# A change to a kernel

A Trainium2 kernel in Tile for eight cores. Each change is traced through the code before it is run; then its result is given, and at the end why.

## The inputs

From the reference program:

~~~python
kernel_name = 'mk_decoder_preln_d1_seqx_r4_e17f54'
~~~

The reference program's inputs, by name, type and shape, before any split over the cores:

~~~text
x: bfloat16 [4, 512, 512]
ctx_2048: bfloat16 [4, 512, 512]
L0_attn_wq: bfloat16 [512, 2048]
L0_attn_wk: bfloat16 [512, 512]
L0_attn_wv: bfloat16 [512, 512]
L0_attn_wo: bfloat16 [2048, 512]
L0_ffn_Wg: bfloat16 [512, 8]
L0_ffn_W1: bfloat16 [8, 512, 704]
L0_ffn_W3: bfloat16 [8, 512, 704]
L0_ffn_W2: bfloat16 [8, 704, 512]
L0_ffn_sw1: bfloat16 [512, 704]
L0_ffn_sw3: bfloat16 [512, 704]
L0_ffn_sw2: bfloat16 [704, 512]
~~~

## The kernel

This version passes the check below. Lines that stand in the diff are not repeated here, as marked.

~~~python
import numpy as np
import ml_dtypes
import concourse.bass as bass
# ... lines 4 to 10 stand in the diff
AF = mybir.ActivationFunctionType
ALU = mybir.AluOpType
AX = mybir.AxisListType
POOL = mybir.EngineType.Pool
GRP = [list(range(8))]
# ... lines 16 to 22 stand in the diff
    return {
        "x": (b, None, None),
        "ctx_2048": (b, None, None),
        "L0_attn_wq": (None, "hbm"),
        "L0_attn_wk": (None, "hbm"),
        "L0_attn_wv": (None, "hbm"),
        "L0_attn_wo": ("hbm", None),
        "L0_ffn_W1": (a, None, None),
        "L0_ffn_W3": (a, None, None),
        "L0_ffn_W2": (a, None, None),
    }
def _rope_table():
    pos = np.arange(512, dtype=np.float32)
    fr = (10000.0 ** (-np.arange(0, 64, 2, dtype=np.float32) / 64)).astype(np.float32)
    th = np.outer(fr, pos).astype(np.float32)
    cs = np.stack([np.cos(th), np.sin(th)], 1)
    return np.tile(cs, (4, 1, 1)).astype(ml_dtypes.bfloat16)
def kernel(tc, ins, outs):
    nc = tc.nc
    V, S, G, T, SP = nc.vector, nc.scalar, nc.gpsimd, nc.tensor, nc.sync
    pid = nc.partition_id(engines=[mybir.EngineType.DVE])
    par = pid % 2
    with (
        tc.sbuf_pool(name="cst", bufs=1) as cst,
        tc.sbuf_pool(name="big", bufs=1) as big,
        tc.sbuf_pool(name="wrk", bufs=2) as wrk,
        tc.sbuf_pool(name="sml", bufs=4) as sml,
        tc.psum_pool(name="psA", bufs=2) as psA,
        tc.psum_pool(name="psB", bufs=2) as psB,
        tc.psum_pool(name="psC", bufs=2) as psC,
        tc.tile_pool(name="drm", bufs=1, space=bass.MemoryType.DRAM) as drm,
    ):
        xt = big.tile([128, 4, 512], BF, name="xt")
        xsrc = ins["x"][0].rearrange("(n p) d -> p n d", p=128)
        for t in range(4):
            SP.dma_start(out=xt[:, t], in_=xsrc[:, t])
        wk = big.tile([128, 4, 256], BF, name="wk")
# ... lines 60 to 77 stand in the diff
            w3 = big.tile([128, 4, 704], BF, name=nm + "3")
            SP.dma_start(out=w3[:], in_=a3.rearrange("(n p) d -> p n d", p=128))
            w2 = big.tile([128, 6, 512], BF, name=nm + "2")
            SP.dma_start(out=w2[:, 0:4], in_=a2[0:512].rearrange("(n p) d -> p n d", p=128))
            SP.dma_start(out=w2[0:96, 4:6], in_=a2[512:704].rearrange("(n p) d -> p n d", p=96))
# ... lines 83 to 139 stand in the diff
                for k in range(4):
                    T.matmul(ps[:, hf], lhsT=lhs(k, hf), rhs=xnT[:, k], start=(k == 0), stop=(k == 3))
            ab = wrk.tile([128, 2, 512], BF, name="ab")
            S.copy(ab[:], ps[:])
            c = wrk.tile([128, 2, 512], BF, name="rc")
            s = wrk.tile([128, 2, 512], BF, name="rsn")
            V.tensor_mul(c[:], ab[:], cs[:, 0:1].to_broadcast([128, 2, 512]))
            V.tensor_mul(s[:], ab[:], cs[:, 1:2].to_broadcast([128, 2, 512]))
            V.tensor_sub(outA, c[:, 0], s[:, 1])
# ... lines 149 to 171 stand in the diff
        cps = psC.tile([16, 128], F32, name="mm")
        T.transpose(cps[:], ca[:], identf[:])
        cm = cst.tile([16, 1], F32, name="cm")
        V.tensor_reduce(cm[:], cps[:], axis=AX.X, op=ALU.max)
        cmb = cst.tile([16, 128], F32, name="cmb")
        V.tensor_copy(cmb[:], cm[:].to_broadcast([16, 128]))
# ... lines 178 to 406 stand in the diff
            G.indirect_dma_start(gt[:, c], None, oeall[:], bass.IndirectOffsetOnAxis(fidx[:, c:c + 1], 0))
            V.scalar_tensor_tensor(fin[:, c], gt[:, c], gk[:, c:c + 1], x2[:, c], ALU.mult, ALU.add)
        with tc.collective(replica_groups=GRP, shared_outs=[xall[0][:], xall[1][:]], sems=1, alternate_barrier_sems=True) as cc:
            (r,) = cc.sems
            inc = 0
            for c in range(2):
                inc += cc.remote_dma_broadcast_einops(xall[c][:], fin[:, c], remote_sem=r, repeat="R p f -> S p R f")
            cc.wait_inc(r, inc, acquire=[xall[0][:], xall[1][:]])
        od = outs[0][:, :, :].rearrange("b (n p) d -> p (b n) d", p=128).rearrange("p (n c) d -> c p n d", c=2)
        for c in range(2):
            for q in range(2):
                (SP, S)[q % 2].dma_start(out=od[c][:, 4 * q:4 * q + 4], in_=xall[c][:, 4 * q:4 * q + 4])
~~~

## The check

Each version is built for the chip and then run in the instruction-level simulator with its race detector on. The run must end, and the outputs must be finite and agree with the reference within bounds. A version can fail by a data race, a semaphore race, a deadlock, NaN or inf, wrong values, a read of memory that it has not written, or a refusal by the build. The simulator fills memory that was never written with NaN and refuses most reads of bytes that still belong to an earlier tile. Tile gives a tile its slot at its first write; tiles of one tag take their slots in the order in which the code first writes them, while other ready work may be reordered; a deadlock over slots is found when the kernel is built.

## Change 1, to the kernel above

~~~diff
--- before.py
+++ after.py
@@ -4,7 +4,9 @@
 from concourse import mybir
 from concourse.masks import make_identity
 from concourse.replica_groups import get_cc_xor_peer_info
+from concourse.libnrt import logical_to_physical_core_id, get_dma_mask_from_physical, CoreAddress
 F32 = mybir.dt.float32
+F8 = mybir.dt.float8e4
 BF = mybir.dt.bfloat16
 I32 = mybir.dt.int32
 U32 = mybir.dt.uint32
@@ -16,7 +18,6 @@
 PAIR = [[0, 1], [2, 3], [4, 5], [6, 7]]
 MT = [128, 128, 128, 128, 96, 96]
 MO = [0, 128, 256, 384, 512, 608]
-MAGIC = 1.5 * 2.0 ** 20
 def input_shard_spec():
     b = ("core_a", "core_b")
     a = ("core_a", "core_b", "hbm")
@@ -60,18 +61,18 @@
         SP.dma_start(out=wk[:], in_=ins["L0_attn_wk"].rearrange("(n p) d -> p n d", p=128))
         cs = cst.tile([128, 2, 512], BF, name="cs")
         SP.dma_start(out=cs[:], in_=nc.inline_tensor(_rope_table(), name="ropetab")[:])
-        wv = big.tile([128, 4, 256], BF, name="wv")
-        SP.dma_start(out=wv[:], in_=ins["L0_attn_wv"].rearrange("(n p) d -> p n d", p=128))
         wq = big.tile([128, 4, 1024], BF, name="wq", tag="wqsel")
         wqs = ins["L0_attn_wq"].rearrange("(n p) d -> p n d", p=128)
         for t in range(4):
             SP.dma_start(out=wq[:, t], in_=wqs[:, t])
+        wv = big.tile([128, 4, 256], BF, name="wv")
+        SP.dma_start(out=wv[:], in_=ins["L0_attn_wv"].rearrange("(n p) d -> p n d", p=128))
         cx = big.tile([128, 4, 512], BF, name="cx")
         SP.dma_start(out=cx[:], in_=ins["ctx_2048"][0].rearrange("(n p) d -> p n d", p=128))
         wo = big.tile([128, 8, 512], BF, name="wo")
         SP.dma_start(out=wo[:], in_=ins["L0_attn_wo"].rearrange("(n p) d -> p n d", p=128))
-        wg = cst.tile([128, 4, 8], BF, name="wg")
-        SP.dma_start(out=wg[:], in_=ins["L0_ffn_Wg"].rearrange("(n p) d -> p n d", p=128))
+        wg = cst.tile([128, 4, 16], BF, name="wg")
+        SP.dma_start(out=wg[:, :, 0:8], in_=ins["L0_ffn_Wg"].rearrange("(n p) d -> p n d", p=128))
         def load_ffn(nm, a1, a3, a2):
             w1 = big.tile([128, 4, 704], BF, name=nm + "1")
             SP.dma_start(out=w1[:], in_=a1.rearrange("(n p) d -> p n d", p=128))
@@ -83,57 +84,64 @@
             return w1, w3, w2
         sw = load_ffn("sw", ins["L0_ffn_sw1"], ins["L0_ffn_sw3"], ins["L0_ffn_sw2"])
         ew = load_ffn("ew", ins["L0_ffn_W1"][0], ins["L0_ffn_W3"][0], ins["L0_ffn_W2"][0])
+        ones = cst.tile([128, 512], BF, name="ones")
+        V.memset(ones[:], 1.0)
+        wrm = psC.tile([128, 512], F32, name="mm")
+        for _ in range(13):
+            T.matmul(wrm[:], lhsT=ones[:, 0:128], rhs=ones[:], start=True, stop=True)
+        V.memset(wg[:, :, 8:9], 1.0 / 512.0)
         ident = cst.tile([128, 128], BF, name="ident")
         make_identity(nc, ident[:])
         identf = cst.tile([128, 128], F32, name="identf")
-        V.tensor_copy(identf[:], ident[:])
-        cmask = cst.tile([128, 128], BF, name="cmask")
-        G.memset(cmask[:], 1.0)
-        G.affine_select(out=cmask[:], in_=cmask[:], compare_op=ALU.is_ge, fill=0.0, base=0,
-                        pattern=[[1, 128]], channel_multiplier=-1)
-        ustr = cst.tile([128, 128], BF, name="ustr")
-        G.memset(ustr[:], 1.0)
-        G.affine_select(out=ustr[:], in_=ustr[:], compare_op=ALU.is_gt, fill=0.0, base=0,
-                        pattern=[[1, 128]], channel_multiplier=-1)
-        ones = cst.tile([128, 128], BF, name="ones")
-        V.memset(ones[:], 1.0)
-        iot = cst.tile([128, 256], BF, name="iot")
-        G.iota(iot[:], pattern=[[1, 256]], base=1, channel_multiplier=0, allow_small_or_imprecise_dtypes=True)
         iot8 = cst.tile([128, 8], F32, name="iot8")
         G.iota(iot8[:], pattern=[[1, 8]], base=0, channel_multiplier=0, allow_small_or_imprecise_dtypes=True)
+        own1 = cst.tile([128, 1], F32, name="own1")
+        V.tensor_copy(own1[:], iot8[:, bass.ds(par, 1)])
+        own0 = cst.tile([128, 1], F32, name="own0")
+        V.tensor_scalar(own0[:], own1[:], -1.0, 1.0, ALU.mult, ALU.add)
         vx = big.tile([128, 4, 4, 65], BF, name="vx")
-        G.memset(vx[:, :, :, 64:65], 1.0)
-        def rsqrt(y, var, eps):
-            vh = sml.tile([128, 1], F32, name="vh")
+        def rsqrt(y, var, n, eps=1e-5):
+            vh = sml.tile([128, n], F32, name="vh%d" % n)
             V.tensor_scalar(vh[:], var, eps, 0.5, ALU.add, ALU.mult)
-            V.tensor_scalar(y[:].bitcast(I32), vh[:].bitcast(I32), -0.5, float(0x5F3759DF - (1 << 22)), ALU.mult, ALU.add)
+            V.tensor_scalar(y.bitcast(I32), vh[:].bitcast(I32), -0.5, float(0x5F3759DF - (1 << 22)), ALU.mult, ALU.add)
             for _ in range(2):
-                t = sml.tile([128, 1], F32, name="nt")
-                V.scalar_tensor_tensor(t[:], y[:], vh[:], y[:], ALU.mult, ALU.mult)
-                V.scalar_tensor_tensor(y[:], t[:], 1.5, y[:], ALU.subtract, ALU.mult)
-        def ln_stats(src, eps=1e-5):
+                t = sml.tile([128, n], F32, name="nt%d" % n)
+                if n == 1:
+                    V.scalar_tensor_tensor(t[:], y, vh[:], y, ALU.mult, ALU.mult)
+                else:
+                    V.tensor_tensor(t[:], y, y, ALU.mult)
+                    V.tensor_tensor(t[:], t[:], vh[:], ALU.mult)
+                V.scalar_tensor_tensor(y, t[:], 1.5, y, ALU.subtract, ALU.mult)
+            return vh
+        def ln_stats(src):
             st = sml.tile([128, 6], F32, name="st")
             V.bn_stats(st[:], src)
             mv = sml.tile([128, 2], F32, name="mv")
             V.bn_aggr(mv[:], st[:])
-            rs = sml.tile([128, 1], F32, name="rs")
-            rsqrt(rs, mv[:, 1:2], eps)
-            return mv, rs
-        def fp8_round(y, eng):
-            m = wrk.tile([128, 512], F32, name="f8m")
-            eng.tensor_single_scalar(m[:].bitcast(I32), y.bitcast(I32), 0x7F800000, ALU.bitwise_and)
-            eng.tensor_scalar(m[:], m[:], 2.0 ** -6, MAGIC, ALU.max, ALU.mult)
-            eng.tensor_tensor(y, y, m[:], ALU.add)
-            eng.tensor_tensor(y, y, m[:], ALU.subtract)
+            return mv
+        def transpose4(src, dst, d2=None):
+            tp = psC.tile([128, 4, 128], BF, name="mm")
+            for k in range(4):
+                T.transpose(tp[:, k], src[:, k * 128:(k + 1) * 128], ident[:])
+            S.copy(dst[:, 0:2], tp[:, 0:2])
+            V.tensor_copy(dst[:, 2:4], tp[:, 2:4])
         xnT = big.tile([128, 4, 512], BF, name="xnT")
+        mv4 = cst.tile([128, 4, 2], F32, name="mv4")
         for t in range(4):
-            mv, rs = ln_stats(xt[:, t])
+            st = sml.tile([128, 6], F32, name="st")
+            V.bn_stats(st[:], xt[:, t])
+            V.bn_aggr(mv4[:, t], st[:])
+        rs4 = cst.tile([128, 4], F32, name="rs4")
+        rsqrt(rs4[:], mv4[:, :, 1], 4)
+        nb4 = cst.tile([128, 4], F32, name="nb4")
+        V.scalar_tensor_tensor(nb4[:], mv4[:, :, 0], -1.0, rs4[:], ALU.mult, ALU.mult)
+        for t in range(4):
             xn = wrk.tile([128, 512], BF, name="xn")
-            V.tensor_scalar(xn[:], xt[:, t], mv[:, 0:1], rs[:], ALU.subtract, ALU.mult)
-            tp = psC.tile([128, 4, 128], BF, name="mm")
-            for k in range(4):
-                T.transpose(tp[:, k], xn[:, k * 128:(k + 1) * 128], ident[:])
-            S.copy(xnT[:, :, t * 128:(t + 1) * 128], tp[:])
+            if t % 2 == 0:
+                V.tensor_scalar(xn[:], xt[:, t], mv4[:, t, 0:1], rs4[:, t:t + 1], ALU.subtract, ALU.mult)
+            else:
+                S.activation(xn[:], xt[:, t], AF.Identity, bias=nb4[:, t:t + 1], scale=rs4[:, t:t + 1])
+            transpose4(xn[:], xnT[:, :, t * 128:(t + 1) * 128])
         def proj_rope(lhs, outA, outB):
             ps = psA.tile([128, 2, 512], F32, name="big")
             for hf in range(2):
@@ -149,23 +157,81 @@
             V.tensor_add(outB, c[:, 1], s[:, 0])
         kAB = big.tile([128, 2, 512], BF, name="kAB")
         wkp = big.tile([128, 4, 2, 128], BF, name="wkp")
-        for k in range(4):
-            V.tensor_copy(wkp[:, k].rearrange("p h (g d) -> p h g d", g=4),
-                          wk[:, k].rearrange("p (g h d) -> p h g d", g=4, h=2))
+        wk5 = wk[:].rearrange("p k (g h d) -> p k g h d", g=4, h=2)
+        for h in range(2):
+            G.tensor_copy(wkp[:, :, h].rearrange("p k (g d) -> p k g d", g=4), wk5[:, :, :, h])
         proj_rope(lambda k, hf: wkp[:, k, hf], kAB[:, 0], kAB[:, 1])
-        for t in range(4):
-            ps = psC.tile([128, 256], F32, name="mm")
-            for k in range(4):
-                T.matmul(ps[:], lhsT=xnT[:, k, t * 128:(t + 1) * 128], rhs=wv[:, k], start=(k == 0), stop=(k == 3))
-            S.copy(vx[:, t, :, 0:64], ps[:].rearrange("p (g d) -> p g d", g=4))
         qAB = big.tile([128, 2, 4, 512], BF, name="qAB")
         wqp = big.tile([128, 4, 8, 128], BF, name="wqp")
         for k in range(4):
-            eng = (V, G)[k % 2]
-            eng.tensor_copy(wqp[:, k].rearrange("p c (g d) -> p c g d", g=4),
-                            wq[:, k].rearrange("p (g c d) -> p c g d", g=4, c=8))
+            (G.tensor_copy, V.tensor_copy, G.tensor_copy, S.copy)[k](
+                wqp[:, k].rearrange("p c (g d) -> p c g d", g=4), wq[:, k].rearrange("p (g c d) -> p c g d", g=4, c=8))
         for j in range(4):
             proj_rope(lambda k, hf, j=j: wqp[:, k, 2 * j + hf], qAB[:, 0, j], qAB[:, 1, j])
+        G.memset(vx[:, :, :, 64:65], 1.0)
+        for t in range(4):
+            ps = psC.tile([128, 256], F32, name="mm")
+            for k in range(4):
+                T.matmul(ps[:], lhsT=xnT[:, k, t * 128:(t + 1) * 128], rhs=wv[:, k], start=(k == 0), stop=(k == 3))
+            S.copy(vx[:, t, :, 0:64], ps[:].rearrange("p (g d) -> p g d", g=4))
+        def attn_scores(qb):
+            pts = []
+            for kb in range(qb + 1):
+                sp = [psA.tile([128, 2, 512], F32, name="big") for _ in range(2)]
+                for gp in range(2):
+                    for hf in range(2):
+                        for g in (2 * gp, 2 * gp + 1):
+                            r = slice(32 * g, 32 * g + 32)
+                            T.matmul(sp[gp][:, g % 2], lhsT=kAB[r, hf, kb * 128:(kb + 1) * 128],
+                                     rhs=qAB[r, hf, :, qb * 128:(qb + 1) * 128], start=(hf == 0), stop=(hf == 1),
+                                     tile_position=(32 * g, 0))
+                pt = wrk.tile([128, 4, 4, 128], BF, name="pt", bufs=6)
+                for gp in range(2):
+                    sl = pt[:, 2 * gp:2 * gp + 2]
+                    S.activation(sl.rearrange("p a j q -> p (a j q)"), sp[gp][:].rearrange("p a q -> p (a q)"),
+                                 AF.Exp, scale=0.125)
+                    if kb == qb:
+                        s8 = sl.rearrange("p a j q -> p (a j) q")
+                        G.affine_select(out=s8, in_=s8, compare_op=ALU.is_ge, fill=0.0, base=0,
+                                        pattern=[[0, 8], [1, 128]], channel_multiplier=-1)
+                pts.append(pt)
+            return pts
+        def attn_out(qb, pts):
+            o = wrk.tile([128, 16, 64], BF, name="o")
+            for g in range(4):
+                pv = psB.tile([128, 4, 65], F32, name="pv")
+                for j in range(4):
+                    for kb in range(qb + 1):
+                        T.matmul(pv[:, j], lhsT=pts[kb][:, g, j], rhs=vx[:, kb, g], start=(kb == 0), stop=(kb == qb))
+                rc = sml.tile([128, 4], F32, name="rcp")
+                V.reciprocal(rc[:], pv[:, :, 64])
+                V.tensor_tensor(o[:, 4 * g:4 * g + 4], pv[:, :, 0:64], rc[:].unsqueeze(2).to_broadcast([128, 4, 64]), ALU.mult)
+            o2 = o[:].rearrange("p h d -> p (h d)")
+            oT = wrk.tile([128, 8, 128], BF, name="oT")
+            for hh in range(2):
+                transpose4(o2[:, 512 * hh:512 * hh + 512], oT[:, 4 * hh:4 * hh + 4])
+            ps = psC.tile([128, 512], F32, name="mm")
+            for c in range(8):
+                T.matmul(ps[:], lhsT=oT[:, c], rhs=wo[:, c], start=(c == 0), stop=(c == 7))
+            return ps
+        part = [big.tile([128, 2, 512], BF, name=f"part{i}") for i in range(2)]
+        acc = [big.tile([128, 512], F32, name=f"acc{i}") for i in range(2)]
+        def attn_fin(i, slot, ps):
+            S.copy(part[i][:, slot], ps[:])
+            if slot == 0:
+                xo = xt[:].rearrange("p a d -> p (a d)")[:, bass.ds((par * 2 + (1 - i)) * 512, 512)]
+                V.scalar_tensor_tensor(acc[i][:], ps[:], own1[:], xo, ALU.mult, ALU.add)
+            else:
+                V.scalar_tensor_tensor(acc[i][:], ps[:], own0[:], acc[i][:], ALU.mult, ALU.add)
+        p3 = attn_scores(3)
+        p1 = attn_scores(1)
+        attn_fin(0, 0, attn_out(3, p3))
+        p2 = attn_scores(2)
+        attn_fin(0, 1, attn_out(1, p1))
+        p0 = attn_scores(0)
+        attn_fin(1, 0, attn_out(2, p2))
+        attn_fin(1, 1, attn_out(0, p0))
+        V.tensor_copy(identf[:], ident[:])
         ca = cst.tile([128, 16], F32, name="ca")
         V.tensor_reduce(ca[:], cx[:].rearrange("p n (b k) -> p (n b) k", b=4), axis=AX.X, op=ALU.max,
                         apply_absolute_value=True)
@@ -178,229 +244,218 @@
         cps2 = psC.tile([128, 16], F32, name="mm")
         T.matmul(cps2[:], lhsT=cmb[:], rhs=identf[0:16, 0:16], start=True, stop=True)
         cinv = cst.tile([128, 16], F32, name="cinv")
-        V.tensor_scalar(cinv[:], cps2[:], 1e-6, 1.0 / 448.0, ALU.max, ALU.mult)
+        V.tensor_scalar(cinv[:], cps2[:], 1e-6, 1.0 / 224.0, ALU.max, ALU.mult)
         csc = cst.tile([128, 16], F32, name="csc")
         V.reciprocal(csc[:], cinv[:])
         wT = big.tile([128, 4, 512], BF, name="wT")
+        cdq = []
         for n in range(4):
-            y = wrk.tile([128, 512], F32, name="qy")
-            y3 = y[:].rearrange("p (b k) -> p b k", b=4)
-            G.tensor_tensor(y3, cx[:, n].rearrange("p (b k) -> p b k", b=4),
-                            csc[:, n * 4:n * 4 + 4].unsqueeze(2).to_broadcast([128, 4, 128]), ALU.mult)
-            fp8_round(y[:], V)
-            dq = wrk.tile([128, 512], BF, name="adq")
-            G.tensor_tensor(dq[:].rearrange("p (b k) -> p b k", b=4), y3,
+            q8 = wrk.tile([128, 4, 128], F8, name="q8c")
+            G.tensor_tensor(q8[:], cx[:, n].rearrange("p (b k) -> p b k", b=4),
+                            csc[:, n * 4:n * 4 + 4].unsqueeze(2).to_broadcast([128, 4, 128]), ALU.mult, saturate=False)
+            dq = wrk.tile([128, 512], BF, name="cdq", bufs=4)
+            G.tensor_tensor(dq[:].rearrange("p (b k) -> p b k", b=4), q8[:],
                             cinv[:, n * 4:n * 4 + 4].unsqueeze(2).to_broadcast([128, 4, 128]), ALU.mult)
-            tp = psC.tile([128, 4, 128], BF, name="mm")
-            for k in range(4):
-                T.transpose(tp[:, k], dq[:, k * 128:(k + 1) * 128], ident[:])
-            S.copy(wT[:, :, n * 128:(n + 1) * 128], tp[:])
-        def attn(qb, dst):
-            pts = []
-            for kb in range(qb + 1):
-                sp = [psA.tile([128, 2, 512], F32, name="big") for _ in range(2)]
-                for hf in range(2):
-                    for g in range(4):
-                        r = slice(32 * g, 32 * g + 32)
-                        T.matmul(sp[g // 2][:, g % 2], lhsT=kAB[r, hf, kb * 128:(kb + 1) * 128],
-                                 rhs=qAB[r, hf, :, qb * 128:(qb + 1) * 128], start=(hf == 0), stop=(hf == 1),
-                                 tile_position=(32 * g, 0))
-                pt = wrk.tile([128, 4, 4, 128], BF, name="pt", bufs=5)
-                for gp in range(2):
-                    sl = pt[:, 2 * gp:2 * gp + 2]
-                    S.activation(sl.rearrange("p a j q -> p (a j q)"), sp[gp][:].rearrange("p a q -> p (a q)"),
-                                 AF.Exp, scale=0.125)
-                    if kb == qb:
-                        s8 = sl.rearrange("p a j q -> p (a j) q")
-                        V.tensor_mul(s8, s8, cmask[:].unsqueeze(1).to_broadcast([128, 8, 128]))
-                pts.append(pt)
-            o = wrk.tile([128, 16, 64], BF, name="o")
-            for g in range(4):
-                pv = psB.tile([128, 4, 65], F32, name="pv")
-                for j in range(4):
-                    for kb in range(qb + 1):
-                        T.matmul(pv[:, j], lhsT=pts[kb][:, g, j], rhs=vx[:, kb, g], start=(kb == 0), stop=(kb == qb))
-                rc = sml.tile([128, 4], F32, name="rcp")
-                V.reciprocal(rc[:], pv[:, :, 64])
-                V.tensor_tensor(o[:, 4 * g:4 * g + 4], pv[:, :, 0:64], rc[:].unsqueeze(2).to_broadcast([128, 4, 64]), ALU.mult)
-            tp = psC.tile([128, 8, 128], BF, name="mm")
-            o2 = o[:].rearrange("p h d -> p (h d)")
-            for c in range(8):
-                T.transpose(tp[:, c], o2[:, c * 128:(c + 1) * 128], ident[:])
-            oT = wrk.tile([128, 8, 128], BF, name="oT")
-            S.copy(oT[:], tp[:])
-            ps = psC.tile([128, 512], F32, name="mm")
-            for c in range(8):
-                T.matmul(ps[:], lhsT=oT[:, c], rhs=wo[:, c], start=(c == 0), stop=(c == 7))
-            V.tensor_copy(dst, ps[:])
-        x2 = big.tile([128, 2, 512], F32, name="x2")
-        x3 = [big.tile([128, 512], BF, name=f"x3_{i}") for i in range(2)]
-        x3T = big.tile([128, 4, 256], BF, name="x3T")
-        gate = cst.tile([128, 2], F32, name="gate")
-        oh = cst.tile([128, 2, 8], BF, name="oh")
-        xall = [big.tile([128, 8, 512], BF, name=f"xall{i}") for i in range(2)]
-        ohall = cst.tile([128, 8, 16], BF, name="ohall")
-        def stage2(i):
-            lt = 1 - i
-            part = big.tile([128, 2, 512], BF, name=f"part{i}")
-            recv = big.tile([128, 512], BF, name=f"recv{i}")
-            attn(3 - i, part[:, 0])
-            attn(1 - i, part[:, 1])
-            with tc.collective(replica_groups=GRP, shared_outs=[recv[:]], sems=1, alternate_barrier_sems=True) as cc:
-                (r,) = cc.sems
-                for arm in tc.SwitchCoreId([POOL], n=512):
-                    p = get_cc_xor_peer_info(arm.logical, 1, node_id_4=arm.node_id_4)
-                    cc.remote_dma(recv[:], part[:, arm.logical % 2], remote_sem=r, pid=p.peer_pid,
-                                  routing_id=p.peer_routing_id, dma_engine_mask=p.peer_dma_mask)
-                cc.wait_inc(r, 16, acquire=[recv[:]])
-            own = part[:].rearrange("p a d -> p (a d)")[:, bass.ds((1 - par) * 512, 512)]
-            xo = xt[:].rearrange("p a d -> p (a d)")[:, bass.ds((par * 2 + (1 - i)) * 512, 512)]
-            x1 = wrk.tile([128, 512], F32, name="x1")
-            V.tensor_tensor(x1[:], own, recv[:], ALU.add)
-            V.tensor_tensor(x1[:], x1[:], xo, ALU.add)
-            mv, rs = ln_stats(x1[:])
-            y = wrk.tile([128, 512], F32, name="qy")
-            y3 = y[:].rearrange("p (b k) -> p b k", b=4)
-            V.tensor_scalar(y[:], x1[:], mv[:, 0:1], rs[:], ALU.subtract, ALU.mult)
-            am = sml.tile([128, 4], F32, name="am")
-            V.tensor_reduce(am[:], y3, axis=AX.X, op=ALU.max, apply_absolute_value=True)
-            ainv = sml.tile([128, 4], F32, name="ainv")
-            V.tensor_scalar(ainv[:], am[:], 1e-4, 1.0 / 448.0, ALU.max, ALU.mult)
-            asc = sml.tile([128, 4], F32, name="asc")
-            V.reciprocal(asc[:], ainv[:])
-            V.tensor_tensor(y3, y3, asc[:].unsqueeze(2).to_broadcast([128, 4, 128]), ALU.mult)
-            fp8_round(y[:], V)
-            dq = wrk.tile([128, 512], BF, name="adq")
-            V.tensor_tensor(dq[:].rearrange("p (b k) -> p b k", b=4), y3,
-                            ainv[:].unsqueeze(2).to_broadcast([128, 4, 128]), ALU.mult)
-            tp = psC.tile([128, 4, 128], BF, name="mm")
-            for k in range(4):
-                T.transpose(tp[:, k], dq[:, k * 128:(k + 1) * 128], ident[:])
-            dT = wrk.tile([128, 4, 128], BF, name="dT")
-            S.copy(dT[:], tp[:])
-            ps = psC.tile([128, 512], F32, name="mm")
-            for k in range(4):
-                T.matmul(ps[:], lhsT=dT[:, k], rhs=wT[:, k], start=(k == 0), stop=(k == 3))
-            V.tensor_tensor(x2[:, lt], x1[:], ps[:], ALU.add)
-            mv, rs = ln_stats(x2[:, lt])
-            V.tensor_scalar(x3[lt][:], x2[:, lt], mv[:, 0:1], rs[:], ALU.subtract, ALU.mult)
-            with tc.collective(replica_groups=GRP, shared_outs=[xall[lt][:]], sems=1, alternate_barrier_sems=True) as cc:
-                (r,) = cc.sems
-                inc = cc.remote_dma_broadcast_einops(xall[lt][:], x3[lt][:], remote_sem=r, repeat="R p f -> S p R f")
-                cc.wait_inc(r, inc, acquire=[xall[lt][:]])
-            tp = psC.tile([128, 4, 128], BF, name="mm")
-            for k in range(4):
-                T.transpose(tp[:, k], x3[lt][:, k * 128:(k + 1) * 128], ident[:])
-            S.copy(x3T[:, :, lt * 128:(lt + 1) * 128], tp[:])
-            lg = psC.tile([128, 8], F32, name="mm")
-            for k in range(4):
-                T.matmul(lg[:], lhsT=x3T[:, k, lt * 128:(lt + 1) * 128], rhs=wg[:, k], start=(k == 0), stop=(k == 3))
-            l8 = sml.tile([128, 8], F32, name="l8")
-            V.tensor_copy(l8[:], lg[:])
-            m8 = sml.tile([128, 8], F32, name="m8")
-            V.max(m8[:], l8[:])
-            i8 = sml.tile([128, 8], U32, name="i8")
-            V.max_index(i8[:], m8[:], l8[:])
-            nm = sml.tile([128, 1], F32, name="nm")
-            V.tensor_scalar(nm[:], m8[:, 0:1], -1.0, None, ALU.mult)
-            e8 = sml.tile([128, 8], F32, name="e8")
-            es = sml.tile([128, 1], F32, name="es")
-            S.activation(e8[:], l8[:], AF.Exp, bias=nm[:], accum_out=es[:])
-            V.reciprocal(gate[:, lt:lt + 1], es[:])
-            ixf = sml.tile([128, 1], F32, name="ixf")
-            V.tensor_copy(ixf[:], i8[:, 0:1])
-            V.tensor_scalar(oh[:, lt], iot8[:], ixf[:], None, ALU.is_equal)
-        stage2(0)
-        stage2(1)
-        with tc.collective(replica_groups=GRP, shared_outs=[ohall[:]], sems=1, alternate_barrier_sems=True) as cc:
-            (r,) = cc.sems
-            inc = cc.remote_dma_broadcast_einops(ohall[:], oh[:].rearrange("p a e -> p (a e)"), remote_sem=r,
-                                                 repeat="R p f -> S p R f")
-            cc.wait_inc(r, inc, acquire=[ohall[:]])
-        oha = ohall[:].rearrange("p r f -> p (r f)")
-        cp = psB.tile([128, 2, 128], F32, name="pv")
-        T.matmul(cp[:, 0], lhsT=ustr[:], rhs=oha, start=True, stop=True)
-        T.matmul(cp[:, 1], lhsT=ones[:], rhs=oha, start=True, stop=True)
-        tot = cst.tile([128, 16, 8], F32, name="tot")
-        V.tensor_copy(tot[:], cp[:, 1].rearrange("p (t e) -> p t e", e=8))
-        pos = cst.tile([128, 16, 8], F32, name="pos")
-        inc_ = cst.tile([128, 17, 8], F32, name="incl")
-        V.memset(inc_[:, 0], 0.0)
-        for t in range(16):
-            V.tensor_tensor(inc_[:, t + 1], inc_[:, t], tot[:, t], ALU.add)
-        V.tensor_tensor(pos[:], inc_[:, 0:16], cp[:, 0].rearrange("p (t e) -> p t e", e=8), ALU.add)
-        me = cst.tile([128, 16], F32, name="me")
-        V.tensor_copy(me[:], ohall[:].rearrange("p r (l e) -> p e (r l)", e=8)[:, bass.ds(pid, 1)].rearrange("p o t -> p (o t)"))
-        pm = cst.tile([128, 16], F32, name="pm")
-        V.tensor_copy(pm[:], pos[:].rearrange("p t e -> p e t")[:, bass.ds(pid, 1)].rearrange("p o t -> p (o t)"))
-        V.scalar_tensor_tensor(pm[:], pm[:], 1.0, me[:], ALU.add, ALU.mult)
-        sel = big.tile([128, 16, 256], BF, name="sel", tag="wqsel")
-        for t in range(16):
-            V.tensor_scalar(sel[:, t], iot[:], pm[:, t:t + 1], None, ALU.is_equal)
-        po = cst.tile([128, 2, 8], F32, name="po")
-        V.tensor_copy(po[:].rearrange("p l e -> p (l e)"), pos[:].rearrange("p t e -> p (t e)")[:, bass.ds(pid * 16, 16)])
-        ohf = cst.tile([128, 2, 8], F32, name="ohf")
-        V.tensor_copy(ohf[:], oh[:])
-        V.tensor_tensor(po[:], po[:], ohf[:], ALU.mult)
-        pn = cst.tile([128, 2], F32, name="pn")
-        V.tensor_reduce(pn[:], po[:], axis=AX.X, op=ALU.add)
-        V.tensor_tensor(ohf[:], ohf[:], iot8[:].unsqueeze(1).to_broadcast([128, 2, 8]), ALU.mult)
-        en = cst.tile([128, 2], F32, name="en")
-        V.tensor_reduce(en[:], ohf[:], axis=AX.X, op=ALU.add)
-        kp = cst.tile([128, 2], F32, name="kp")
-        V.tensor_scalar(kp[:], pn[:], 256.0, None, ALU.is_lt)
-        gk = cst.tile([128, 2], F32, name="gk")
-        V.tensor_tensor(gk[:], gate[:], kp[:], ALU.mult)
-        V.tensor_scalar(pn[:], pn[:], 255.0, None, ALU.min)
-        V.scalar_tensor_tensor(pn[:], en[:], 256.0, pn[:], ALU.mult, ALU.add)
-        fidx = cst.tile([128, 2], U32, name="fidx")
-        V.tensor_copy(fidx[:], pn[:])
-        def ffn_up(w1, w3, rhs, hT):
-            for mp in range(3):
-                w = MT[2 * mp]
-                p1 = psA.tile([128, 2, 256], F32, name="big")
-                p3 = psA.tile([128, 2, 256], F32, name="big")
-                for ww, pp in ((w1, p1), (w3, p3)):
-                    for a in range(2):
-                        o = MO[2 * mp + a]
+            transpose4(dq[:], wT[:, :, n * 128:(n + 1) * 128])
+            cdq.append(dq)
+        gps = psC.tile([128, 4, 16], F32, name="mm")
+        for k in range(4):
+            for n in range(4):
+                T.matmul(gps[:, k, 0:9], lhsT=cdq[n][:, k * 128:(k + 1) * 128], rhs=wg[:, n, 0:9], start=(n == 0), stop=(n == 3))
+        gw = cst.tile([128, 4, 16], BF, name="gw")
+        V.tensor_copy(gw[:, :, 0:9], gps[:, :, 0:9])
+        cwp = psC.tile([128, 8], F32, name="mm")
+        for k in range(4):
+            T.matmul(cwp[:], lhsT=ones[:, 0:128], rhs=wg[:, k, 0:8], start=(k == 0), stop=(k == 3))
+        cw = cst.tile([128, 8], F32, name="cw")
+        V.tensor_copy(cw[:], cwp[:])
+        ustr = cst.tile([128, 128], BF, name="ustr")
+        G.memset(ustr[:], 1.0)
+        G.affine_select(out=ustr[:], in_=ustr[:], compare_op=ALU.is_gt, fill=0.0, base=0,
+                        pattern=[[1, 128]], channel_multiplier=-1)
+        em = cst.tile([128, 8], F32, name="em")
+        V.tensor_reduce(em[:], identf[:].rearrange("p (t e) -> p e t", e=8), axis=AX.X, op=ALU.add)
+        tpre = cst.tile([128, 16, 8], BF, name="tpre")
+        V.tensor_copy(tpre[:], em[:].unsqueeze(1).to_broadcast([128, 16, 8]))
+        G.affine_select(out=tpre[:], in_=tpre[:], compare_op=ALU.is_gt, fill=0.0, base=0,
+                        pattern=[[8, 16], [0, 8]], channel_multiplier=-1)
+        iot = cst.tile([128, 256], BF, name="iot")
+        G.iota(iot[:], pattern=[[1, 256]], base=1, channel_multiplier=0, allow_small_or_imprecise_dtypes=True)
+        def ffn_up(w1, w3, rhs, hT, cols):
+            for m0, m1, w in ((0, 4, 128), (4, 6, 96)):
+                n = m1 - m0
+                pp = psA.tile([128, 2, 4, 128], F32, name="big")
+                for a, ww in enumerate((w1, w3)):
+                    for m in range(m0, m1):
                         for k in range(4):
-                            T.matmul(pp[0:w, a], lhsT=ww[:, k, o:o + w], rhs=rhs[:, k], start=(k == 0), stop=(k == 3))
-                sg = wrk.tile([128, 2, 256], BF, name="sg")
-                S.activation(sg[0:w], p1[0:w], AF.Silu)
-                V.tensor_tensor(hT[0:w, 2 * mp:2 * mp + 2], sg[0:w], p3[0:w], ALU.mult)
+                            T.matmul(pp[0:w, a, m - m0], lhsT=ww[:, k, MO[m]:MO[m] + w], rhs=rhs[:, k, cols],
+                                     start=(k == 0), stop=(k == 3))
+                th = wrk.tile([128, 4, 128], F32, name="th")
+                S.activation(th[0:w, 0:n], pp[0:w, 0, 0:n], AF.Tanh, scale=0.5)
+                u = wrk.tile([128, 4, 128], F32, name="sg")
+                V.scalar_tensor_tensor(u[0:w, 0:n], th[0:w, 0:n], 1.0, pp[0:w, 0, 0:n], ALU.add, ALU.mult)
+                V.scalar_tensor_tensor(hT[0:w, m0:m1, cols], u[0:w, 0:n], 0.5, pp[0:w, 1, 0:n], ALU.mult, ALU.mult)
         def ffn_down(w2, hT, c):
             ps = psC.tile([128, 512], F32, name="mm")
             for m in range(6):
                 T.matmul(ps[:], lhsT=hT[0:MT[m], m, c * 128:(c + 1) * 128], rhs=w2[0:MT[m], m], start=(m == 0), stop=(m == 5))
             return ps
+        x2 = big.tile([128, 2, 512], F32, name="x2")
+        x3 = [big.tile([128, 512], BF, name=f"x3_{i}") for i in range(2)]
+        x3T = big.tile([128, 4, 256], BF, name="x3T")
+        rs3 = cst.tile([128, 2], F32, name="rs3")
+        l8 = cst.tile([128, 2, 8], F32, name="l8")
+        m8 = cst.tile([128, 2, 8], F32, name="m8")
+        oh = cst.tile([128, 2, 8], BF, name="oh")
+        xall = [big.tile([128, 8, 512], BF, name=f"xall{i}") for i in range(2)]
+        ohall = cst.tile([128, 8, 16], BF, name="ohall")
         hS = big.tile([128, 6, 256], BF, name="hS")
-        ffn_up(sw[0], sw[1], x3T, hS)
-        for c in range(2):
-            ps = ffn_down(sw[2], hS, c)
-            V.tensor_tensor(x2[:, c], x2[:, c], ps[:], ALU.add)
+        def stage2(i):
+            lt = 1 - i
+            cols = slice(lt * 128, lt * 128 + 128)
+            recv = big.tile([128, 512], BF, name=f"recv{i}")
+            with tc.collective(replica_groups=GRP, shared_outs=[recv[:]], sems=1, alternate_barrier_sems=True) as cc:
+                (r,) = cc.sems
+                for arm in tc.SwitchCoreId([POOL], n=512):
+                    p = get_cc_xor_peer_info(arm.logical, 1, node_id_4=arm.node_id_4)
+                    cc.remote_dma(recv[:], part[i][:, arm.logical % 2], remote_sem=r, pid=p.peer_pid,
+                                  routing_id=p.peer_routing_id, dma_engine_mask=p.peer_dma_mask)
+                cc.wait_inc(r, 16, acquire=[recv[:]])
+            x1 = wrk.tile([128, 512], F32, name="x1")
+            V.tensor_tensor(x1[:], acc[i][:], recv[:], ALU.add)
+            mv = ln_stats(x1[:])
+            xc = wrk.tile([128, 512], F32, name="xc")
+            V.tensor_scalar(xc[:], x1[:], mv[:, 0:1], None, ALU.subtract)
+            am = sml.tile([128, 4], F32, name="am")
+            V.tensor_reduce(am[:], xc[:].rearrange("p (b k) -> p b k", b=4), axis=AX.X, op=ALU.max,
+                            apply_absolute_value=True)
+            rs = sml.tile([128, 1], F32, name="rs")
+            vh = rsqrt(rs[:], mv[:, 1:2], 1)
+            cl = sml.tile([128, 1], F32, name="cl")
+            V.tensor_scalar(cl[:], vh[:], rs[:], 2e-4, ALU.mult, ALU.mult)
+            ainv = sml.tile([128, 4], F32, name="ainv")
+            V.tensor_scalar(ainv[:], am[:], cl[:], 1.0 / 224.0, ALU.max, ALU.mult)
+            asc = sml.tile([128, 4], F32, name="asc")
+            V.reciprocal(asc[:], ainv[:])
+            dsc = sml.tile([128, 4], F32, name="dsc")
+            V.tensor_scalar(dsc[:], ainv[:], rs[:], None, ALU.mult)
+            q8 = wrk.tile([128, 4, 128], F8, name="q8")
+            dq = wrk.tile([128, 4, 128], BF, name="adq")
+            for b in range(4):
+                xb = xc[:, b * 128:(b + 1) * 128]
+                if b < 2:
+                    S.activation(q8[:, b], xb, AF.Copy, scale=asc[:, b:b + 1], saturate=False)
+                    S.activation(dq[:, b], q8[:, b], AF.Copy, scale=dsc[:, b:b + 1])
+                else:
+                    V.tensor_scalar(q8[:, b], xb, asc[:, b:b + 1], None, ALU.mult, saturate=False)
+                    V.tensor_scalar(dq[:, b], q8[:, b], dsc[:, b:b + 1], None, ALU.mult)
+            x1b = wrk.tile([128, 512], BF, name="x1b")
+            S.copy(x1b[:], x1[:])
+            x1T = wrk.tile([128, 4, 128], BF, name="x1T")
+            transpose4(x1b[:], x1T[:])
+            dT = wrk.tile([128, 4, 128], BF, name="dT")
+            transpose4(dq[:].rearrange("p b k -> p (b k)"), dT[:])
+            lg = psB.tile([128, 16], F32, name="pv")
+            for k in range(4):
+                T.matmul(lg[:, 0:9], lhsT=x1T[:, k], rhs=wg[:, k, 0:9], start=(k == 0), stop=False)
+            for k in range(4):
+                T.matmul(lg[:, 0:9], lhsT=dT[:, k], rhs=gw[:, k, 0:9], start=False, stop=(k == 3))
+            ps = psC.tile([128, 512], F32, name="mm")
+            for k in range(4):
+                T.matmul(ps[:], lhsT=dT[:, k], rhs=wT[:, k], start=(k == 0), stop=(k == 3))
+            nm = sml.tile([128, 1], F32, name="nm")
+            V.tensor_scalar(nm[:], lg[:, 8:9], -1.0, None, ALU.mult)
+            V.scalar_tensor_tensor(l8[:, lt], cw[:], nm[:], lg[:, 0:8], ALU.mult, ALU.add)
+            V.max(m8[:, lt], l8[:, lt])
+            i8 = sml.tile([128, 8], U32, name="i8")
+            V.max_index(i8[:], m8[:, lt], l8[:, lt])
+            ixf = sml.tile([128, 1], F32, name="ixf")
+            V.tensor_copy(ixf[:], i8[:, 0:1])
+            V.tensor_scalar(oh[:, lt], iot8[:], ixf[:], None, ALU.is_equal)
+            V.tensor_tensor(x2[:, lt], x1[:], ps[:], ALU.add)
+            mv = ln_stats(x2[:, lt])
+            rsqrt(rs3[:, lt:lt + 1], mv[:, 1:2], 1)
+            V.tensor_scalar(x3[lt][:], x2[:, lt], mv[:, 0:1], rs3[:, lt:lt + 1], ALU.subtract, ALU.mult)
+            if i == 1:
+                with tc.collective(replica_groups=GRP, shared_outs=[ohall[:]], sems=1, alternate_barrier_sems=True) as cc:
+                    (r,) = cc.sems
+                    inc = cc.remote_dma_broadcast_einops(ohall[:], oh[:].rearrange("p a e -> p (a e)"), remote_sem=r,
+                                                         repeat="R p f -> S p R f")
+                    cc.wait_inc(r, inc, acquire=[ohall[:]])
+            with tc.collective(replica_groups=GRP, shared_outs=[xall[lt][:]], sems=1, alternate_barrier_sems=True) as cc:
+                (r,) = cc.sems
+                inc = cc.remote_dma_broadcast_einops(xall[lt][:], x3[lt][:], remote_sem=r, repeat="R p f -> S p R f")
+                cc.wait_inc(r, inc, acquire=[xall[lt][:]])
+            transpose4(x3[lt][:], x3T[:, :, cols])
+        def shared(lt):
+            ffn_up(sw[0], sw[1], x3T, hS, slice(lt * 128, lt * 128 + 128))
+            ps = ffn_down(sw[2], hS, lt)
+            V.tensor_tensor(x2[:, lt], x2[:, lt], ps[:], ALU.add)
+        stage2(0)
+        stage2(1)
+        oha = ohall[:].rearrange("p r f -> p (r f)")
+        ct = psB.tile([128, 128], F32, name="pv")
+        T.matmul(ct[:], lhsT=oha, rhs=ones[:, 0:128], start=True, stop=True)
+        cnt = cst.tile([128, 128], BF, name="cnt")
+        S.copy(cnt[:], ct[:])
+        pos = psB.tile([128, 16, 8], F32, name="pv")
+        T.matmul(pos[:].rearrange("p t e -> p (t e)"), lhsT=ustr[:], rhs=oha, start=True, stop=False)
+        T.matmul(pos[:].rearrange("p t e -> p (t e)"), lhsT=cnt[:], rhs=tpre[:].rearrange("p t e -> p (t e)"), start=False, stop=True)
+        pm = cst.tile([128, 16], F32, name="pm")
+        V.scalar_tensor_tensor(pm[:].unsqueeze(1), pos[:].rearrange("p t e -> p e t")[:, bass.ds(pid, 1)], 1.0,
+                               ohall[:].rearrange("p r (l e) -> p e (r l)", e=8)[:, bass.ds(pid, 1)], ALU.add, ALU.mult)
+        sel = big.tile([128, 16, 256], BF, name="sel", tag="wqsel")
+        order = [2 * r + lt for lt in (1, 0) for r in range(8)]
+        for n, t in enumerate(order):
+            (G if n % 3 == 2 else V).tensor_scalar(sel[:, t], iot[:], pm[:, t:t + 1], None, ALU.is_equal)
+        po = cst.tile([128, 2, 8], F32, name="po")
+        V.tensor_tensor(po[:].rearrange("p l e -> p (l e)"), pos[:].rearrange("p t e -> p (t e)")[:, bass.ds(pid * 16, 16)],
+                        oh[:].rearrange("p l e -> p (l e)"), ALU.mult)
+        pn = cst.tile([128, 2], F32, name="pn")
+        V.tensor_reduce(pn[:], po[:], axis=AX.X, op=ALU.add)
+        ohf = cst.tile([128, 2, 8], F32, name="ohf")
+        V.tensor_tensor(ohf[:], oh[:], iot8[:].unsqueeze(1).to_broadcast([128, 2, 8]), ALU.mult)
+        en = cst.tile([128, 2], F32, name="en")
+        V.tensor_reduce(en[:], ohf[:], axis=AX.X, op=ALU.add)
+        kp = cst.tile([128, 2], F32, name="kp")
+        V.tensor_scalar(kp[:], pn[:], 256.0, None, ALU.is_lt)
+        V.tensor_scalar(pn[:], pn[:], 255.0, None, ALU.min)
+        V.scalar_tensor_tensor(pn[:], en[:], 256.0, pn[:], ALU.mult, ALU.add)
+        fidx = cst.tile([128, 2], U32, name="fidx")
+        V.tensor_copy(fidx[:], pn[:])
+        shared(1)
+        shared(0)
         xdT = big.tile([128, 4, 256], BF, name="xdT")
-        for kp2 in range(2):
-            ps = psB.tile([128, 2, 256], F32, name="pv")
-            for a in range(2):
-                k = kp2 * 2 + a
-                for n, (lt, r) in enumerate([(lt, r) for lt in (1, 0) for r in range(8)]):
-                    T.matmul(ps[:, a], lhsT=xall[lt][:, r, k * 128:(k + 1) * 128], rhs=sel[:, 2 * r + lt],
-                             start=(n == 0), stop=(n == 15))
-            S.copy(xdT[:, 2 * kp2:2 * kp2 + 2], ps[:])
+        dp = [psB.tile([128, 2, 256], F32, name="pv") for _ in range(2)]
+        for n, (lt, r) in enumerate([(lt, r) for lt in (1, 0) for r in range(8)]):
+            for k in range(4):
+                T.matmul(dp[k // 2][:, k % 2], lhsT=xall[lt][:, r, k * 128:(k + 1) * 128], rhs=sel[:, 2 * r + lt],
+                         start=(n == 0), stop=(n == 15))
+        S.copy(xdT[:, 0:2], dp[0][:])
+        V.tensor_copy(xdT[:, 2:4], dp[1][:])
         hE = big.tile([128, 6, 256], BF, name="hE")
-        ffn_up(ew[0], ew[1], xdT, hE)
         oeall = drm.tile([2048, 512], BF, name="oeall")
         oev = oeall[:].rearrange("(r s p) f -> s r p f", r=8, s=2)
         oe = [big.tile([128, 512], BF, name=f"oe{c}") for c in range(2)]
-        for c in range(2):
-            ps = ffn_down(ew[2], hE, c)
-            V.tensor_copy(oe[c][:], ps[:])
         with tc.collective(replica_groups=GRP, shared_outs=[oeall[:]], sems=1, alternate_barrier_sems=True) as cc:
             (r,) = cc.sems
             inc = 0
             for c in range(2):
+                ffn_up(ew[0], ew[1], xdT, hE, slice(c * 128, c * 128 + 128))
+                ps = ffn_down(ew[2], hE, c)
+                S.copy(oe[c][:], ps[:])
                 inc += cc.remote_dma_broadcast_einops(oev[c], oe[c][:], remote_sem=r, repeat="R p f -> S R p f")
             cc.wait_inc(r, inc, acquire=[oeall[:]])
+        gk = cst.tile([128, 2], F32, name="gk")
+        for lt in range(2):
+            nm = sml.tile([128, 1], F32, name="gnm")
+            V.scalar_tensor_tensor(nm[:], m8[:, lt, 0:1], -1.0, rs3[:, lt:lt + 1], ALU.mult, ALU.mult)
+            e8 = sml.tile([128, 8], F32, name="e8")
+            es = sml.tile([128, 1], F32, name="es")
+            S.activation(e8[:], l8[:, lt], AF.Exp, bias=nm[:], scale=rs3[:, lt:lt + 1], accum_out=es[:])
+            gt_ = sml.tile([128, 1], F32, name="gt_")
+            V.reciprocal(gt_[:], es[:])
+            V.tensor_tensor(gk[:, lt:lt + 1], gt_[:], kp[:, lt:lt + 1], ALU.mult)
         fin = big.tile([128, 2, 512], BF, name="fin")
         gt = big.tile([128, 2, 512], BF, name="gt")
         for c in range(2):
~~~

### Trace

1. Hunks in order.
- Imports: two names and `F8` added. `MAGIC` removed.
- Loads: the `wv` load moves after `wq`. `wg` widens from 8 to 16 columns.
- Setup: `ones` becomes [128, 512]. A 13-matmul warm-up goes into `wrm` (psC "mm"). `own0`, `own1`, `mv4`, `rs4`, `nb4` are new. `rsqrt` takes APs and `fp8_round` is gone.
- Projections: V work moves after Q, and the weight copies move between engines.
- Attention: split into `attn_scores`, `attn_out`, `attn_fin`. `pt` goes from 5 to 6 slots, and `acc0`, `acc1` (F32) are new.
- Context: `q8c`, `cdq` (4 slots), `gps`, `gw`, `cw`, `tpre` are new.
- FFN: `ffn_up` works on 128 columns with F32 `th` and `sg`.
- `stage2`: new `xc`, `q8`, `x1b`, `x1T`. Logits come from `x1T` and `gw`.
- Tail: `pos` by two matmuls, `dp` with its loops exchanged, and expert FFN inside the last collective.

2. Softmax slots: could `pt` starve? `p3` takes 4 and `p1` takes 2, so 6 are live. `attn_out(3, p3)` frees four before `p2` needs 3. After `attn_out(1, p1)`, `p0` needs one. Six slots suffice, so there is no deadlock here.

3. Residual selection. `own1` reads `iot8` at column `par`, so it equals the parity. Slot 0 gets weight `own1` and slot 1 gets `own0 = 1 - own1`. The peer is sent `part[i][:, arm.logical % 2]`. An odd core sends slot 1 and keeps slot 0, which is consistent.

4. Normalization scale. Each Newton step `(t - 1.5) * y` flips the sign, and two steps restore it. `cl` is 0.5(var+eps)·rs·2e-4, or 1e-4·std, which is the old 1e-4 floor before multiplication by `rs`. `dsc = ainv * rs` restores scale. At 1/224 the scaled maximum is 224, half the old 448. Whether the builder takes `saturate=False` and a pointer scale on `AF.Copy`, the Trainium skill does not say.

5. Router algebra. `gps[:, k]` sums `cdq[n]` transposed times `wg[:, n]`, giving context-transposed times gate weights. `dT` times `gw` then equals the update's logits. Column 8 holds 1/512, so `lg[:, 8]` is the mean and `cw * nm` removes it. `wg` columns 9 to 15 are never written, but only `0:9` is read. The four `gps` groups share a bank but run one after another, k outside and n inside, so each closes before the next starts.

6. Positions. `tpre` keeps 8t − p > 0. For p = 8t'+e' this holds exactly for t' < t, so `cnt` adds the counts of earlier tiles, and `ustr` adds earlier tokens in the tile. Both matmuls form one group. This holds.

7. Dispatch: does the loop exchange disturb accumulation? `dp[0]` is [128, 2, 256] F32, 2048 bytes, one bank holding both k = 0 and k = 1. The loop is now n outside, k inside, with `start=(n == 0)`.
- n=0, k=0: clears the bank's bits, writes columns 0 to 255, sets their bits.
- n=0, k=1: clears the whole bank's bits, k=0's included, then writes 256 to 511.
- n=1, k=0: `start=False` finds the bits clear and overwrites, so the n=0 product is lost.
- n=1, k=1: bits set, so it adds. Trips up to n=15 add normally.

The Trainium skill's PSUM page says a second group's first matmul in a bank clears the first group's bits and the partial sum is overwritten with no error. So `xdT[:, 0]` and `xdT[:, 2]` lose tile lt=1, r=0: those tokens reach their experts with half their features missing. On a chip the values are finite but wrong, if the kernel reaches this point.

8. Space: several tags grew, so does SBUF still hold everything? Bytes per partition follow.
- big, first part: xt 4096, wk 2048, wv 2048, wq/sel 8192, cx 4096, wo 8192, two FFN sets 2 × (5632 + 5632 + 6144) = 34816. Running total 63488.
- big, second part: vx 2080, xnT 4096, kAB 2048, wkp 2048, qAB 8192, wqp 8192, part 4096, acc 4096, wT 4096. Running total 102432.
- big, rest: x2 4096, x3 2048, x3T 2048, xall 16384, hS 3072, recv 2048, xdT 2048, hE 3072, oe 2048, fin 2048, gt 2048. Total 143392.
- wrk: xn 2048, ab, rc, rsn 4096 each, pt 6 × 4096 = 24576, o 4096, oT 4096, q8c 1024, cdq 4096, th 4096, sg 4096, x1 4096, xc 4096, q8 1024, adq, x1b, x1T, dT 2048 each. Total 77824.

big and wrk give 221216.
- cst: cs 2048, ones 1024, identf 512, cmb 512, iot 512, ident, ustr, tpre, cnt, ohall 256 each; small tiles padded to 32 bytes bring about 7168.
- sml: about 20 tags × 4 × 32 = 2560.

The sum is about 230944 bytes.

9. Comparison with the limit. The Trainium skill's SBUF page gives 224 KiB active, 229376 bytes, and about 208 KiB, 212992 bytes, after the descriptor scratch. The new total passes the second by about 18 KB and the first by about 1.5 KB.

Is the counting itself sound? The same count on the earlier version: big lacks `acc`, 139296. wrk holds qy 4096, f8m 4096, adq 2048, xn 2048, ab/rc/rsn 12288, pt 20480, o 4096, oT 4096, x1 4096, dT 2048, sg 2048, giving 61440. cst is about 7.2 KB and sml about 2.3 KB. That makes about 210300, just inside 212992, which agrees with its passing. The growth is `acc` 4096 and wrk 16384, about 20 KB against under 3 KB of slack.

10. Could tags share to avoid this? Only `sel` names a common tag, `wqsel`. All other tiles use their own names as tags, and all pools stay open through the kernel, so nothing printed gives the space back.

11. Remaining places. PSUM is psA 2 × 2 banks, psB 2, psC 2, eight in all, and `pp` still takes two. The `ohall` exchange precedes the `xall[0]` exchange on every core. Each vector instruction reads at most one PSUM tensor.

12. Weighing. Two faults stand. The dispatch overwrite would give wrong values on a chip. The space overflow is met earlier, while slots are laid out in the build, and does not depend on schedule. The forecast is a refusal for lack of SBUF, with wrong values as the alternative should the allocator fit it.

Verdict before the run: the build refuses it (chance of passing: 3 in 100).

### Result

The version was refused by the build.

~~~text
ValueError: Not enough space for pool "wrk" with 76 kb per partition, max_allocated=0 in MemoryType.SB. There was 60.8125 kb per partition left
Pool allocated at kernel.py:57
~~~

## Trying a fix

Steps 8 and 9 found it: the counted 77824 bytes are the message's 76 kb for `wrk`, against 60.8125 kb left, and `sml` needs 2.5 kb more. Dead tiles must lend slots. Step 7's two accumulation groups per bank are mended too.

~~~diff
--- before.py
+++ after.py
@@ -248,5 +248,5 @@
         csc = cst.tile([128, 16], F32, name="csc")
         V.reciprocal(csc[:], cinv[:])
-        wT = big.tile([128, 4, 512], BF, name="wT")
+        wT = big.tile([128, 4, 512], BF, name="xnT")
         cdq = []
         for n in range(4):
@@ -291,7 +291,7 @@
                             T.matmul(pp[0:w, a, m - m0], lhsT=ww[:, k, MO[m]:MO[m] + w], rhs=rhs[:, k, cols],
                                      start=(k == 0), stop=(k == 3))
-                th = wrk.tile([128, 4, 128], F32, name="th")
+                th = wrk.tile([128, 4, 128], F32, name="rc")
                 S.activation(th[0:w, 0:n], pp[0:w, 0, 0:n], AF.Tanh, scale=0.5)
-                u = wrk.tile([128, 4, 128], F32, name="sg")
+                u = wrk.tile([128, 4, 128], F32, name="rsn")
                 V.scalar_tensor_tensor(u[0:w, 0:n], th[0:w, 0:n], 1.0, pp[0:w, 0, 0:n], ALU.add, ALU.mult)
                 V.scalar_tensor_tensor(hT[0:w, m0:m1, cols], u[0:w, 0:n], 0.5, pp[0:w, 1, 0:n], ALU.mult, ALU.mult)
@@ -322,8 +322,8 @@
                                   routing_id=p.peer_routing_id, dma_engine_mask=p.peer_dma_mask)
                 cc.wait_inc(r, 16, acquire=[recv[:]])
-            x1 = wrk.tile([128, 512], F32, name="x1")
+            x1 = wrk.tile([128, 512], F32, name="ab")
             V.tensor_tensor(x1[:], acc[i][:], recv[:], ALU.add)
             mv = ln_stats(x1[:])
-            xc = wrk.tile([128, 512], F32, name="xc")
+            xc = wrk.tile([128, 512], F32, name="o")
             V.tensor_scalar(xc[:], x1[:], mv[:, 0:1], None, ALU.subtract)
             am = sml.tile([128, 4], F32, name="am")
@@ -350,5 +350,5 @@
                     V.tensor_scalar(q8[:, b], xb, asc[:, b:b + 1], None, ALU.mult, saturate=False)
                     V.tensor_scalar(dq[:, b], q8[:, b], dsc[:, b:b + 1], None, ALU.mult)
-            x1b = wrk.tile([128, 512], BF, name="x1b")
+            x1b = wrk.tile([128, 512], BF, name="xn")
             S.copy(x1b[:], x1[:])
             x1T = wrk.tile([128, 4, 128], BF, name="x1T")
@@ -427,11 +427,11 @@
         shared(0)
         xdT = big.tile([128, 4, 256], BF, name="xdT")
-        dp = [psB.tile([128, 2, 256], F32, name="pv") for _ in range(2)]
+        dp = [psA.tile([128, 2, 512], F32, name="big") for _ in range(2)]
         for n, (lt, r) in enumerate([(lt, r) for lt in (1, 0) for r in range(8)]):
             for k in range(4):
-                T.matmul(dp[k // 2][:, k % 2], lhsT=xall[lt][:, r, k * 128:(k + 1) * 128], rhs=sel[:, 2 * r + lt],
+                T.matmul(dp[k // 2][:, k % 2, 0:256], lhsT=xall[lt][:, r, k * 128:(k + 1) * 128], rhs=sel[:, 2 * r + lt],
                          start=(n == 0), stop=(n == 15))
-        S.copy(xdT[:, 0:2], dp[0][:])
-        V.tensor_copy(xdT[:, 2:4], dp[1][:])
+        S.copy(xdT[:, 0:2], dp[0][:, :, 0:256])
+        V.tensor_copy(xdT[:, 2:4], dp[1][:, :, 0:256])
         hE = big.tile([128, 6, 256], BF, name="hE")
         oeall = drm.tile([2048, 512], BF, name="oeall")
~~~

Sharing takes 18432 bytes from `wrk`, leaving 58 kb, and 4096 from `big`, so about 64.8 kb stands open for `wrk` and the 2.5 kb of `sml`. Every borrowed slot's first owner is dead by then, and at most two tiles of a tag are live. `dp` gets one bank per k within the two `psA` slots. The risk is an unseen refusal of the new fp8 forms or of values beyond bounds. Chance of passing: 77 in 100.

The patched version was refused by the build.

~~~text
AssertionError: kernel uses fp8 or fp4 data, an int8 or uint8 matmul operand or a block-scaled matmul, none of which is allowed: InstTensorScalarPtr.float8e4
assert not 'InstTensorScalarPtr.float8e4'
~~~

### A second try, on top of the first

The first try's cause was right: the space refusal is gone, and a fault it hid now shows. The new message bars fp8 data and names `float8e4` on a tensor-scalar instruction. That fits `V.tensor_scalar(q8[:, b], ...)` and its read back, blocks 2 and 3 in `stage2`. The change added `F8` and put `q8` and `q8c` in place of `fp8_round`; the `S.activation` pair on `q8` and the two `G.tensor_tensor` calls on `q8c` carry the same slip. A repair must supply the rounding in F32. The removed arithmetic does so: the exponent, at least 2^-6, times 1.5 * 2^20 is added and subtracted, leaving three mantissa bits. Its grid reaches 448, so both 1/224 factors return to 1/448. Halving was of use only to the narrower fp8 range.

~~~diff
--- before.py
+++ after.py
@@ -7,5 +7,5 @@
 from concourse.libnrt import logical_to_physical_core_id, get_dma_mask_from_physical, CoreAddress
 F32 = mybir.dt.float32
-F8 = mybir.dt.float8e4
+MAGIC = 1.5 * 2.0 ** 20
 BF = mybir.dt.bfloat16
 I32 = mybir.dt.int32
@@ -120,4 +120,10 @@
             V.bn_aggr(mv[:], st[:])
             return mv
+        def fp8_round(y, eng):
+            m = wrk.tile([128, 512], F32, name="rsn")
+            eng.tensor_single_scalar(m[:].bitcast(I32), y.bitcast(I32), 0x7F800000, ALU.bitwise_and)
+            eng.tensor_scalar(m[:], m[:], 2.0 ** -6, MAGIC, ALU.max, ALU.mult)
+            eng.tensor_tensor(y, y, m[:], ALU.add)
+            eng.tensor_tensor(y, y, m[:], ALU.subtract)
         def transpose4(src, dst, d2=None):
             tp = psC.tile([128, 4, 128], BF, name="mm")
@@ -245,5 +251,5 @@
         T.matmul(cps2[:], lhsT=cmb[:], rhs=identf[0:16, 0:16], start=True, stop=True)
         cinv = cst.tile([128, 16], F32, name="cinv")
-        V.tensor_scalar(cinv[:], cps2[:], 1e-6, 1.0 / 224.0, ALU.max, ALU.mult)
+        V.tensor_scalar(cinv[:], cps2[:], 1e-6, 1.0 / 448.0, ALU.max, ALU.mult)
         csc = cst.tile([128, 16], F32, name="csc")
         V.reciprocal(csc[:], cinv[:])
@@ -251,9 +257,11 @@
         cdq = []
         for n in range(4):
-            q8 = wrk.tile([128, 4, 128], F8, name="q8c")
-            G.tensor_tensor(q8[:], cx[:, n].rearrange("p (b k) -> p b k", b=4),
-                            csc[:, n * 4:n * 4 + 4].unsqueeze(2).to_broadcast([128, 4, 128]), ALU.mult, saturate=False)
+            y = wrk.tile([128, 512], F32, name="rc")
+            y3 = y[:].rearrange("p (b k) -> p b k", b=4)
+            G.tensor_tensor(y3, cx[:, n].rearrange("p (b k) -> p b k", b=4),
+                            csc[:, n * 4:n * 4 + 4].unsqueeze(2).to_broadcast([128, 4, 128]), ALU.mult)
+            fp8_round(y[:], V)
             dq = wrk.tile([128, 512], BF, name="cdq", bufs=4)
-            G.tensor_tensor(dq[:].rearrange("p (b k) -> p b k", b=4), q8[:],
+            G.tensor_tensor(dq[:].rearrange("p (b k) -> p b k", b=4), y3,
                             cinv[:, n * 4:n * 4 + 4].unsqueeze(2).to_broadcast([128, 4, 128]), ALU.mult)
             transpose4(dq[:], wT[:, :, n * 128:(n + 1) * 128])
@@ -335,19 +343,23 @@
             V.tensor_scalar(cl[:], vh[:], rs[:], 2e-4, ALU.mult, ALU.mult)
             ainv = sml.tile([128, 4], F32, name="ainv")
-            V.tensor_scalar(ainv[:], am[:], cl[:], 1.0 / 224.0, ALU.max, ALU.mult)
+            V.tensor_scalar(ainv[:], am[:], cl[:], 1.0 / 448.0, ALU.max, ALU.mult)
             asc = sml.tile([128, 4], F32, name="asc")
             V.reciprocal(asc[:], ainv[:])
             dsc = sml.tile([128, 4], F32, name="dsc")
             V.tensor_scalar(dsc[:], ainv[:], rs[:], None, ALU.mult)
-            q8 = wrk.tile([128, 4, 128], F8, name="q8")
             dq = wrk.tile([128, 4, 128], BF, name="adq")
             for b in range(4):
                 xb = xc[:, b * 128:(b + 1) * 128]
                 if b < 2:
-                    S.activation(q8[:, b], xb, AF.Copy, scale=asc[:, b:b + 1], saturate=False)
-                    S.activation(dq[:, b], q8[:, b], AF.Copy, scale=dsc[:, b:b + 1])
+                    S.activation(xb, xb, AF.Copy, scale=asc[:, b:b + 1])
                 else:
-                    V.tensor_scalar(q8[:, b], xb, asc[:, b:b + 1], None, ALU.mult, saturate=False)
-                    V.tensor_scalar(dq[:, b], q8[:, b], dsc[:, b:b + 1], None, ALU.mult)
+                    V.tensor_scalar(xb, xb, asc[:, b:b + 1], None, ALU.mult)
+            fp8_round(xc[:], V)
+            for b in range(4):
+                xb = xc[:, b * 128:(b + 1) * 128]
+                if b < 2:
+                    S.activation(dq[:, b], xb, AF.Copy, scale=dsc[:, b:b + 1])
+                else:
+                    V.tensor_scalar(dq[:, b], xb, dsc[:, b:b + 1], None, ALU.mult)
             x1b = wrk.tile([128, 512], BF, name="xn")
             S.copy(x1b[:], x1[:])
~~~

No fp8 tile is left, and the rounding is that of the passing kernel. Its F32 tiles borrow the `rc` and `rsn` slots, two deep and free by then, while `xc` is rounded in place, so `wrk` falls to 56 kb. No fp8 operand remains at a matmul. The remaining risk is the router: `gw` in BF might move an expert choice, and a further fault may still be hidden. Chance of passing: 77 in 100.

The patched version passed the check.

The run confirms that the tiles fit and that F32 rounding is accepted; the patched version was not run on a chip. The patch cures both refusals for the check. It gives up the direct fp8 conversion, and `wT` must now wait for the last read of `xnT`. The separate banks for `dp` were tested only together with the rest.

## Why change 1 failed

The message and the code give the rule: pools are placed one after another in SBUF, and each tag holds `bufs` slots of its largest tile. Before the change, fewer and smaller tags kept the sum inside the limit. The second refusal adds a rule of the check: fp8 data is not allowed in a kernel. The F32 `fp8_round` had kept to it.

On a chip. The build refuses this version, so no program exists and nothing reaches a chip.

The trace in hindsight. Steps 8 and 9 decided the first refusal, and the count of `wrk` holds to the byte. `big` at 143392 also recounts. With the approximate 212992 usable bytes of step 9, the message leaves 7328 bytes for `cst`, against the trace's "about 7168".

Step 1 has two slips, neither of which touches the verdict. The import adds three names, not two. The expert FFN moves into the `oeall` collective, which is not the last one, since the exchange of `fin` follows it. Step 9 gives the earlier `sml` as about 2.3 KB, but its 16 tags of four 32-byte slots make 2048 bytes; the slack is still under 3 KB.

Step 10 holds for the version as traced, but tiles that share a name share slots, as "mm" does, and the patch used that.

Step 4 asked only whether the forms around fp8 would be taken. The ban on fp8 data itself was missed by the whole trace and showed once the tiles fitted. So step 12 is wrong to count two faults and to name wrong values as the alternative: with the space found, the build refuses the fp8 data before any value is computed. The patched version keeps a pointer scale on `AF.Copy`, so that form is accepted. `saturate=False` went with the fp8 tiles.

Step 7's fault was mended in the first try, before any version reached the simulator, so its effect was not run. In the patched version each `k` has a bank of its own, and the exchanged loops stay.

To carry over. When a rewrite adds names, slots or wider dtypes to a pool in a nearly full SBUF, add up every tag times its slots, pool by pool, against what the earlier pools leave. Ask of each new dtype whether the check allows it at all: a refusal over space can hide a refusal over the dtype.
